# A change to a kernel

A Trainium2 kernel in Tile for eight cores. Each change is traced through the code before it is run; then its result is given, and at the end why.

## The inputs

From the reference program:

~~~python
kernel_name = 'mk_adj_resnorm_d1_adj_r2_e8f7cf'
~~~

The reference program's inputs, by name, type and shape, before any split over the cores:

~~~text
x: bfloat16 [32, 256, 384]
adj: bfloat16 [32, 256, 256]
L0_gnn_wq: bfloat16 [384, 384]
L0_gnn_bq: bfloat16 [384]
L0_gnn_wk: bfloat16 [384, 384]
L0_gnn_bk: bfloat16 [384]
L0_gnn_wv: bfloat16 [384, 384]
L0_gnn_bv: bfloat16 [384]
L0_gnn_wo: bfloat16 [384, 384]
L0_gnn_bo: bfloat16 [384]
L0_gnn_w1: bfloat16 [384, 1536]
L0_gnn_b1: bfloat16 [1536]
L0_gnn_w2: bfloat16 [1536, 384]
L0_gnn_b2: bfloat16 [384]
L0_gnn_alpha1: bfloat16 [384]
L0_gnn_gamma1: bfloat16 [384]
L0_gnn_alpha2: bfloat16 [384]
L0_gnn_gamma2: bfloat16 [384]
~~~

## The kernel

This version passes the check below.

~~~python
import concourse.bass as bass
from concourse import mybir
from concourse.libnrt import PhysicalAddress, get_fabric, logical_to_physical_core_id
BF = mybir.dt.bfloat16
F32 = mybir.dt.float32
ACT = mybir.ActivationFunctionType
ALU = mybir.AluOpType
NB, T, D, H, DH, F = 4, 256, 384, 8, 48, 1536
TOK = NB * T
SCALE = DH ** -0.5
def input_shard_spec():
    c = ("core_a", "core_b", "hbm")
    return {"x": (c, None, None), "adj": (c, None, None)}
def kernel(tc, ins, outs):
    nc = tc.nc
    out = outs[0]
    g = {k[7:]: v for k, v in ins.items() if k.startswith("L0_gnn_")}
    x, adj = ins["x"], ins["adj"]
    xf = x[:, :, :].rearrange("b t d -> (b t) d")
    with (
        tc.sbuf_pool(name="const", bufs=1) as cp,
        tc.sbuf_pool(name="work", bufs=2) as wp,
        tc.psum_pool(name="psA", bufs=2) as psA,
        tc.psum_pool(name="psB", bufs=2) as psB,
        tc.psum_pool(name="psT", bufs=2) as psT,
    ):
        xt = cp.tile([128, 8, D], BF, name="xt")
        wqk = wp.tile([128, 2, 3, D], BF, name="wqk", tag="pT")
        wq, wk = wqk[:, 0], wqk[:, 1]
        wv = cp.tile([128, 3, D], BF, name="wv")
        wo = cp.tile([128, 3, D], BF, name="wo")
        w1 = cp.tile([128, 3, F], BF, name="w1")
        w2 = cp.tile([128, 12, D], BF, name="w2")
        ad = wp.tile([128, NB, 2, T], BF, name="ad", tag="pT")
        R = cp.tile([8, 128], BF, name="R")
        R2 = cp.tile([18, 128], BF, name="R2")
        warm = cp.tile([128, 512], BF, name="warm")
        eps = cp.tile([128, 2], F32, name="eps")
        ident = cp.tile([128, 128], BF, name="ident")
        ones = cp.tile([128, 128], BF, name="ones")
        wqp = cp.tile([128, 3, H, 64], BF, name="wqp")
        wkp = cp.tile([128, 3, H, 64], BF, name="wkp")
        va = cp.tile([128, 8, H, 50], BF, name="va")
        mhalf = cp.tile([128, 2], F32, name="mhalf")
        kw = {k: g[k][:, :].rearrange("(c p) f -> p c f", p=128) for k in ("wq", "wk", "wv", "wo", "w1", "w2")}
        xk = xf.rearrange("(n p) d -> p n d", p=128)
        nc.vector.memset(warm[:], 0.0)
        nc.vector.memset(R[:], 0.0)
        nc.gpsimd.memset(ones[:], 1.0)
        nc.sync.dma_start(out=xt[:, 0:4], in_=xk[:, 0:4])
        nc.scalar.dma_start(out=wq, in_=kw["wq"])
        nc.sync.dma_start(out=wk, in_=kw["wk"])
        nc.gpsimd.affine_select(out=ident[:], in_=ones[:], compare_op=ALU.is_equal, fill=0.0,
                                base=0, pattern=[[-1, 128]], channel_multiplier=1)
        for i, v_ in enumerate(("bq", "bk")):
            nc.scalar.dma_start(out=R[4 * i:4 * i + 4, :].rearrange("q (j e) -> q j e", j=2)[:, :, 0:DH],
                                in_=g[v_][:].rearrange("(q j d) -> q j d", q=4, j=2))
        for (v_, a, n) in (("bv", 8, 3), ("gamma1", 11, 3), ("b1", 14, 12)):
            nc.gpsimd.dma_start(out=R2[a - 8:a - 8 + n, :], in_=g[v_][:].rearrange("(n p) -> n p", p=128))
        nc.sync.dma_start(out=wv[:], in_=kw["wv"])
        nc.sync.dma_start(out=ad[:, 0:2], in_=adj[0:2, :, :].rearrange("b (n p) k -> p b n k", p=128))
        nc.sync.dma_start(out=xt[:, 4:8], in_=xk[:, 4:8])
        nc.sync.dma_start(out=ad[:, 2:4], in_=adj[2:4, :, :].rearrange("b (n p) k -> p b n k", p=128))
        nc.sync.dma_start(out=wo[:], in_=kw["wo"])
        rows = {}
        def load_row(v_):
            t_ = cp.tile([128, D], BF, name="r_" + v_)
            nc.sync.dma_start(out=t_[:], in_=g[v_][:].unsqueeze(0).broadcast_to([128, D]))
            rows[v_] = t_
        for v_ in ("bo", "alpha1", "gamma1", "b2"):
            load_row(v_)
        nc.sync.dma_start(out=w1[:], in_=kw["w1"])
        for v_ in ("alpha2", "gamma2"):
            load_row(v_)
        nc.sync.dma_start(out=w2[:], in_=kw["w2"])
        nc.vector.memset(wqp[:, :, :, DH:64], 0.0)
        nc.vector.memset(wkp[:, :, :, DH:64], 0.0)
        nc.vector.memset(va[:, :, :, DH:DH + 1], 1.0)
        nc.vector.memset(mhalf[:], -0.5)
        nc.vector.memset(eps[:, 0:1], 1e-6)
        nc.vector.memset(eps[:, 1:2], 1e-5)
        nc.vector.tensor_copy(wqp[:, :, :, 0:DH], wq.rearrange("p c (h e) -> p c h e", h=H))
        nc.vector.tensor_copy(wkp[:, :, :, 0:DH], wk.rearrange("p c (h e) -> p c h e", h=H))
        cols = cp.tile([128, 8], F32, name="cols")
        cols2 = cp.tile([128, 18], F32, name="cols2")
        bqs = cp.tile([128, 4], F32, name="bqs")
        bvb = cp.tile([128, 3, 128], BF, name="bvb")
        def warm_up(k):
            pw = psA.tile([128, 2, 512], F32, name="s")
            for i in range(k):
                nc.tensor.matmul(pw[:, i % 2, :], warm[:, 0:128], warm[:], start=True, stop=True)
        def columns1():
            ptr = psT.tile([128, 8], BF, name="tp")
            nc.tensor.transpose(ptr[:], R[:], ident[0:8, 0:8])
            nc.vector.tensor_copy(cols[:], ptr[:])
            nc.vector.tensor_scalar(bqs[:], cols[:, 0:4], SCALE, None, ALU.mult)
        def columns2():
            ptr = psT.tile([128, 18], BF, name="tp")
            nc.tensor.transpose(ptr[:], R2[:], ident[0:18, 0:18])
            nc.vector.tensor_copy(cols2[:], ptr[:])
            nc.vector.tensor_copy(bvb[:], ptr[:, 0:3].unsqueeze(2).broadcast_to([128, 3, 128]))
        qT = wp.tile([128, 4, TOK], BF, name="qT", tag="hT")
        kT = wp.tile([128, 4, TOK], BF, name="kT", tag="hT")
        ea = [cp.tile([128, 2, T], BF, name=f"ea{b}") for b in range(NB)]
        sums = cp.tile([128, 8, H], F32, name="sums")
        xT = [cp.tile([128, 3, 512], BF, name=f"xT{i}") for i in range(2)]
        x1T = [cp.tile([128, 3, 512], BF, name=f"x1T{i}") for i in range(2)]
        x1b = [cp.tile([128, D], BF, name=f"x1b{i}") for i in range(8)]
        xb = [cp.tile([128, D], BF, name=f"xb{i}") for i in range(8)]
        xg = [cp.tile([128, D], BF, name=f"xg{i}") for i in range(8)]
        every = cp.tile([128, 56, D], BF, name="every")
        mine = cp.tile([128, 8, D], BF, name="mine")
        rbo = cp.tile([128, D], BF, name="rbo")
        g1b = cp.tile([128, D], BF, name="g1b")
        def rstd(ssq, n, scale, eps):
            v_ = wp.tile([128, n], F32, name="rv")
            nc.gpsimd.tensor_scalar(v_[:], ssq, scale, eps, ALU.mult, ALU.add)
            r_ = wp.tile([128, n], F32, name="rr")
            nc.gpsimd.tensor_tensor(r_[:], v_[:], mhalf[:, 0:n], ALU.pow)
            return r_
        def rstd_act(ssq, scale, which):
            v_ = wp.tile([128, 1], F32, name="rv")
            nc.scalar.activation(v_[:], ssq, ACT.Sqrt, bias=eps[:, which:which + 1], scale=scale)
            r_ = wp.tile([128, 1], F32, name="rr")
            nc.vector.reciprocal(r_[:], v_[:])
            return r_
        def x_transpose(n):
            pt = psT.tile([128, 3, 128], BF, name="tp")
            for c in range(3):
                nc.tensor.transpose(pt[:, c, :], xt[:, n, c * 128:(c + 1) * 128], ident[:])
            dst = xT[n // 4][:, :, (n % 4) * 128:(n % 4 + 1) * 128]
            if n % 2:
                nc.scalar.copy(dst, pt[:])
            else:
                nc.vector.tensor_copy(dst, pt[:])
        def adj_transpose(b):
            pa = psT.tile([128, 2, 2, 128], BF, name="tp")
            for kt in range(2):
                for qt in range(2):
                    nc.tensor.transpose(pa[:, kt, qt, :], ad[:, b, qt, kt * 128:(kt + 1) * 128], ident[:])
            nc.scalar.activation(ea[b][:], pa[:].rearrange("p k n t -> p k (n t)"), ACT.Exp)
        def qk(hf, pr, evacuate=True):
            ps = psA.tile([128, 2, 512], F32, name="s")
            for i, w_ in enumerate((wqp, wkp)):
                for c in range(3):
                    nc.tensor.matmul(ps[:, i, :], w_[:, c, 2 * pr:2 * pr + 2, :].rearrange("p h e -> p (h e)"),
                                     xT[hf][:, c, :], start=(c == 0), stop=(c == 2))
            if evacuate:
                qk_evacuate(hf, pr, ps)
            return ps
        def qk_evacuate(hf, pr, ps):
            ts = slice(hf * 512, (hf + 1) * 512)
            nc.scalar.activation(qT[:, pr, ts], ps[:, 0, :], ACT.Identity, bias=bqs[:, pr:pr + 1], scale=SCALE)
            nc.vector.tensor_scalar(kT[:, pr, ts], ps[:, 1, :], cols[:, 4 + pr:5 + pr], None, ALU.add)
        def vproj(n):
            ps = psB.tile([128, D], F32, name="mm")
            for c in range(3):
                nc.tensor.matmul(ps[:], xT[n // 4][:, c, (n % 4) * 128:(n % 4 + 1) * 128], wv[:, c, :],
                                 start=(c == 0), stop=(c == 2))
            nc.vector.tensor_copy(va[:, n, :, 0:DH], ps[:].rearrange("p (h e) -> p h e", h=H))
        pTs = {}
        def scores(b, pr):
            if pr == 0:
                pTs[b] = wp.tile([128, H, 2, T], BF, name="pT", tag="pT")
            ps = psA.tile([128, 2, 512], F32, name="s")
            for kt in range(2):
                for j in range(2):
                    nc.tensor.matmul(ps[:, j, kt * 256:(kt + 1) * 256],
                                     kT[64 * j:64 * j + 64, pr, b * T + kt * 128: b * T + kt * 128 + 128],
                                     qT[64 * j:64 * j + 64, pr, b * T:(b + 1) * T], start=True, stop=True)
            e_ = wp.tile([128, 2, 512], BF, name="e_")
            nc.scalar.activation(e_[:], ps[:], ACT.Exp)
            nc.vector.tensor_tensor(pTs[b][:, 2 * pr:2 * pr + 2].rearrange("p j k t -> p j (k t)"), e_[:],
                                    ea[b][:].rearrange("p k t -> p (k t)").unsqueeze(1).broadcast_to([128, 2, 512]),
                                    ALU.mult)
        ctxs, xns = {}, {}
        def pv(n):
            b, qt = n // 2, n % 2
            pc = psB.tile([128, H, 49], F32, name="mm")
            for h in range(H):
                for kt in range(2):
                    nc.tensor.matmul(pc[:, h, :], pTs[b][:, h, kt, qt * 128:(qt + 1) * 128],
                                     va[:, 2 * b + kt, h, 0:49], start=(kt == 0), stop=(kt == 1))
            nc.vector.tensor_copy(sums[:, n, :], pc[:, :, 48])
            rs = wp.tile([128, H], F32, name="rs")
            nc.vector.reciprocal(rs[:], sums[:, n, :])
            ctxs[n] = wp.tile([128, H, DH], BF, name="ctx")
            nc.vector.tensor_tensor(ctxs[n][:], pc[:, :, 0:DH], rs[:].unsqueeze(2).broadcast_to([128, H, DH]), ALU.mult)
        def ctx_transpose(n):
            pt = psT.tile([128, 3, 128], BF, name="tp")
            c2 = ctxs[n][:].rearrange("p h e -> p (h e)")
            for c in range(3):
                nc.tensor.transpose(pt[:, c, :], c2[:, c * 128:(c + 1) * 128], ident[:])
            ctxs[n] = wp.tile([128, 3, 128], BF, name="ctxT")
            nc.scalar.copy(ctxs[n][:], pt[:])
        def wo_norm(n):
            po = psB.tile([128, D], F32, name="mm")
            for c in range(3):
                nc.tensor.matmul(po[:], ctxs[n][:, c, :], wo[:, c, :], start=(c == 0), stop=(c == 2))
            y = wp.tile([128, D], F32, name="y")
            nc.vector.tensor_tensor(y[:], po[:], xb[n][:], ALU.add)
            sq = wp.tile([128, D], BF, name="sq")
            ssq = wp.tile([128, 1], F32, name="ssq")
            nc.scalar.activation(sq[:], y[:], ACT.Square, accum_out=ssq[:])
            r_ = rstd(ssq[:], 1, 1.0 / D, 1e-6)
            xns[n] = wp.tile([128, D], BF, name="xn")
            nc.vector.scalar_tensor_tensor(xns[n][:], y[:], r_[:], rows["alpha1"][:], ALU.mult, ALU.mult)
            nc.gpsimd.tensor_tensor(x1b[n][:], xns[n][:], g1b[:], ALU.add)
        def x1_transpose(n):
            pt = psT.tile([128, 3, 128], BF, name="tp")
            for c in range(3):
                nc.tensor.transpose(pt[:, c, :], xns[n][:, c * 128:(c + 1) * 128], ident[:])
            nc.vector.tensor_tensor(x1T[n // 4][:, :, (n % 4) * 128:(n % 4 + 1) * 128], pt[:],
                                    cols2[:, 3:6].unsqueeze(2).broadcast_to([128, 3, 128]), ALU.add)
        hTs = {}
        def ff1(hf, m2):
            if m2 == 0:
                hTs[hf] = wp.tile([128, 12, 512], BF, name="hT", tag="hT")
            ps = psA.tile([128, 2, 512], F32, name="s")
            for j in range(2):
                m = 2 * m2 + j
                for c in range(3):
                    nc.tensor.matmul(ps[:, j, :], w1[:, c, m * 128:(m + 1) * 128], x1T[hf][:, c, :],
                                     start=(c == 0), stop=(c == 2))
                nc.scalar.activation(hTs[hf][:, m, :], ps[:, j, :], ACT.Silu, bias=cols2[:, 6 + m:7 + m])
        def residual_g(n):
            nc.gpsimd.tensor_tensor(xg[n][:], xt[:, n], rows["gamma2"][:], ALU.add)
        def ff2(n):
            hf, i = n // 4, n % 4
            pz = psB.tile([128, D], F32, name="mm")
            for m in range(12):
                nc.tensor.matmul(pz[:], hTs[hf][:, m, i * 128:(i + 1) * 128], w2[:, m, :], start=(m == 0), stop=(m == 11))
            y2 = wp.tile([128, D], F32, name="y2")
            nc.vector.tensor_tensor(y2[:], pz[:], x1b[n][:], ALU.add)
            sq = wp.tile([128, D], BF, name="sq")
            ssq = wp.tile([128, 1], F32, name="ssq")
            nc.scalar.activation(sq[:], y2[:], ACT.Square, accum_out=ssq[:])
            r_ = rstd_act(ssq[:], 1.0 / D, 0) if hf else rstd(ssq[:], 1, 1.0 / D, 1e-6)
            v1 = wp.tile([128, D], F32, name="v1")
            nc.vector.tensor_tensor(v1[:], y2[:], rows["alpha2"][:], ALU.mult)
            v = wp.tile([128, D], F32, name="v")
            nc.vector.scalar_tensor_tensor(v[:], v1[:], r_[:], xg[n][:], ALU.mult, ALU.add)
            st = wp.tile([128, 6], F32, name="st")
            nc.vector.bn_stats(st[:], v[:])
            mv = wp.tile([128, 2], F32, name="mv")
            nc.vector.bn_aggr(mv[:], st[:])
            r2 = rstd_act(mv[:, 1:2], 1.0, 1) if hf else rstd(mv[:, 1:2], 1, 1.0, 1e-5)
            nc.vector.tensor_scalar(mine[:, n, :], v[:], mv[:, 0:1], r2[:], ALU.subtract, ALU.mult)
        def row_const():
            pr_ = psB.tile([128, D], F32, name="mm")
            for c in range(3):
                nc.tensor.matmul(pr_[:], bvb[:, c, :], wo[:, c, :], start=(c == 0), stop=(c == 2))
            nc.vector.tensor_tensor(rbo[:], pr_[:], rows["bo"][:], ALU.add)
            nc.gpsimd.tensor_tensor(g1b[:], rows["gamma1"][:], rows["b2"][:], ALU.add)
        def residual_b(n):
            nc.gpsimd.tensor_tensor(xb[n][:], xt[:, n], rbo[:], ALU.add)
        steps = """
        WU12 XT0 XT1 XT2 XT3 QC AT0 QK01 S00 QK02 S01 AT1 QK03 S02 VP0 S03 VP1 S10 VP2 S11 VP3 S12 AT2 AT3 S13
        RC RB0 RB1 XT4 XT5 PV0 XT6 PV1 XT7 QK10 CT0 CT1 RB2 RB3 QK11 WO0 S20 WO1 QK12 PV2 S21 PV3 XN0 QK13 XN1
        RB4 RB5 S22 CT2 CT3 VP4 S23 WO2 VP5 WO3 S30 VP6 VP7 S31 RB6 RB7 XN2 S32 XN3 PV4 S33 PV5
        FA00 CT4 CT5 FA01 WO4 WO5 PV6 FA02 PV7 RG0 RG1 XN4 FA03 XN5 CT6 CT7 FA04 WO6 FA05 WO7 RG2 RG3 FB0 XN6 FB1
        XN7 RG4 RG5 FB2 FB3 RG6 RG7 FA10 FA11 FA12 FA13 FA14 FA15 FB4 FB5 FB6 FB7
        """.split()
        def qk_first():
            ps = qk(0, 0, False)
            columns1()
            columns2()
            qk_evacuate(0, 0, ps)
        call = dict(QC=qk_first, WU=warm_up, XT=x_transpose, AT=adj_transpose, QK=qk, S=scores, VP=vproj, PV=pv, CT=ctx_transpose, WO=wo_norm,
                    XN=x1_transpose, FA=ff1, FB=ff2, RC=row_const, RB=residual_b, RG=residual_g)
        def run(names):
            for st_ in names:
                k = st_.rstrip("0123456789")
                arg = st_[len(k):]
                call[k](*([int(arg)] if k == "WU" else (int(c) for c in arg)))
        ov = out[:, :, :].rearrange("(r b) (t p) d -> r p (b t) d", b=NB, p=128)
        fabric = get_fabric()
        pieces = ((0, 4), (4, 6), (6, 7), (7, 8))
        def exchange(cc, which):
            for arm in tc.SwitchCoreId([mybir.EngineType.Pool, mybir.EngineType.SP]):
                rank = arm.logical % 8
                first = arm.logical - rank
                def address(r):
                    return PhysicalAddress.from_phys(logical_to_physical_core_id(first + r, arm.node_id_4),
                                                     node_id=arm.node_id_4)
                def mask(r):
                    me, to = address(r), address(0)
                    return fabric.reachable_engines(me.rid, int(me.se_id), to.rid, int(to.se_id))
                for gi in which:
                    lo, hi = pieces[gi]
                    w = hi - lo
                    if rank:
                        to = address(0)
                        cc.remote_dma(every[:, lo * 7 + (rank - 1) * w: lo * 7 + rank * w, :], mine[:, lo:hi, :],
                                      remote_sem=cc.sems[gi], pid=to.pnc, routing_id=to.rid, dma_engine_mask=mask(rank))
                    else:
                        nc.sync.dma_start(out=ov[0, :, lo:hi], in_=mine[:, lo:hi, :])
                        if gi == 0:
                            cc.wait_entry_barrier(synchronizes=[every[:]])
                        cc.wait_inc(cc.sems[gi], sum(bin(mask(r)).count("1") for r in range(1, 8)), acquire=[every[:]])
                        got = every[:, lo * 7:hi * 7].rearrange("p (r t) d -> p r t d", t=w)
                        for t in range(w):
                            nc.sync.dma_start(out=ov[1:8, :, lo + t].rearrange("r p d -> p r d"), in_=got[:, :, t])
        cut = steps.index("FA12")
        with tc.collective(replica_groups=[list(range(8))], shared_outs=[every[:]], sems=len(pieces)) as cc:
            with tc.manual_schedule(engines={mybir.EngineType.PE}):
                run(steps[:cut])
            exchange(cc, [0])
            with tc.manual_schedule(engines={mybir.EngineType.PE}):
                run(steps[cut:])
            exchange(cc, [1, 2, 3])
~~~

## The check

Each version is built for the chip and then run in the instruction-level simulator with its race detector on. The run must end, and the outputs must be finite and agree with the reference within bounds. A version can fail by a data race, a semaphore race, a deadlock, NaN or inf, wrong values, a read of memory that it has not written, or a refusal by the build. The simulator fills memory that was never written with NaN and refuses most reads of bytes that still belong to an earlier tile. Tile gives a tile its slot at its first write; tiles of one tag take their slots in the order in which the code first writes them, while other ready work may be reordered; a deadlock over slots is found when the kernel is built. The race detector takes semaphore waits and drains, with what follows from them, as order. Queue order serves between TensorE's matmuls and transposes, except in the row-tile case below; on another engine it does not order a compute instruction's write after an earlier compute instruction's read, whatever the distance. It also counts as data races, when nothing orders them, two engines on one PSUM bank and 32-partition quadrant, reads included; two matmuls from different row tiles of one tiling mode into one bank and quadrant; and two Pool instructions in which different Q7 cores both read or both write the same 16 partitions, the cores being counted from each operand's start partition. A wait on an engine's compute instruction covers its earlier compute instructions. Most reads of SBUF or PSUM bytes last written under another tensor's name are refused, padding included.

## Change 1, to the kernel above

~~~diff
--- before.py
+++ after.py
@@ -197,7 +197,7 @@
             po = psB.tile([128, D], F32, name="mm")
             for c in range(3):
                 nc.tensor.matmul(po[:], ctxs[n][:, c, :], wo[:, c, :], start=(c == 0), stop=(c == 2))
-            y = wp.tile([128, D], F32, name="y")
+            y = wp.tile([128, D], BF, name="y")
             nc.vector.tensor_tensor(y[:], po[:], xb[n][:], ALU.add)
             sq = wp.tile([128, D], BF, name="sq")
             ssq = wp.tile([128, 1], F32, name="ssq")
@@ -213,38 +213,42 @@
             nc.vector.tensor_tensor(x1T[n // 4][:, :, (n % 4) * 128:(n % 4 + 1) * 128], pt[:],
                                     cols2[:, 3:6].unsqueeze(2).broadcast_to([128, 3, 128]), ALU.add)
         hTs = {}
-        def ff1(hf, m2):
-            if m2 == 0:
-                hTs[hf] = wp.tile([128, 12, 512], BF, name="hT", tag="hT")
-            ps = psA.tile([128, 2, 512], F32, name="s")
-            for j in range(2):
-                m = 2 * m2 + j
+        def ff1(gr, part):
+            w = 256 if gr else 512
+            k = 1024 // w
+            if part == 0:
+                hTs[gr] = wp.tile([128, 12, w], BF, name="hT", tag="hT")
+            src = x1T[1][:, :, (gr - 1) * 256:gr * 256] if gr else x1T[0][:]
+            ps = psA.tile([128, k, w], F32, name="s")
+            for j in range(k):
+                m = k * part + j
                 for c in range(3):
-                    nc.tensor.matmul(ps[:, j, :], w1[:, c, m * 128:(m + 1) * 128], x1T[hf][:, c, :],
+                    nc.tensor.matmul(ps[:, j, :], w1[:, c, m * 128:(m + 1) * 128], src[:, c],
                                      start=(c == 0), stop=(c == 2))
-                nc.scalar.activation(hTs[hf][:, m, :], ps[:, j, :], ACT.Silu, bias=cols2[:, 6 + m:7 + m])
+                nc.scalar.activation(hTs[gr][:, m, :], ps[:, j, :], ACT.Silu, bias=cols2[:, 6 + m:7 + m])
         def residual_g(n):
             nc.gpsimd.tensor_tensor(xg[n][:], xt[:, n], rows["gamma2"][:], ALU.add)
         def ff2(n):
-            hf, i = n // 4, n % 4
+            residual_g(n)
+            gr, i = (n // 2 - 1, n % 2) if n > 3 else (0, n)
             pz = psB.tile([128, D], F32, name="mm")
             for m in range(12):
-                nc.tensor.matmul(pz[:], hTs[hf][:, m, i * 128:(i + 1) * 128], w2[:, m, :], start=(m == 0), stop=(m == 11))
-            y2 = wp.tile([128, D], F32, name="y2")
+                nc.tensor.matmul(pz[:], hTs[gr][:, m, i * 128:(i + 1) * 128], w2[:, m, :], start=(m == 0), stop=(m == 11))
+            y2 = wp.tile([128, D], BF, name="y2")
             nc.vector.tensor_tensor(y2[:], pz[:], x1b[n][:], ALU.add)
             sq = wp.tile([128, D], BF, name="sq")
             ssq = wp.tile([128, 1], F32, name="ssq")
             nc.scalar.activation(sq[:], y2[:], ACT.Square, accum_out=ssq[:])
-            r_ = rstd_act(ssq[:], 1.0 / D, 0) if hf else rstd(ssq[:], 1, 1.0 / D, 1e-6)
-            v1 = wp.tile([128, D], F32, name="v1")
+            r_ = rstd_act(ssq[:], 1.0 / D, 0) if n > 5 else rstd(ssq[:], 1, 1.0 / D, 1e-6)
+            v1 = wp.tile([128, D], BF, name="v1")
             nc.vector.tensor_tensor(v1[:], y2[:], rows["alpha2"][:], ALU.mult)
-            v = wp.tile([128, D], F32, name="v")
+            v = wp.tile([128, D], BF, name="v")
             nc.vector.scalar_tensor_tensor(v[:], v1[:], r_[:], xg[n][:], ALU.mult, ALU.add)
             st = wp.tile([128, 6], F32, name="st")
             nc.vector.bn_stats(st[:], v[:])
             mv = wp.tile([128, 2], F32, name="mv")
             nc.vector.bn_aggr(mv[:], st[:])
-            r2 = rstd_act(mv[:, 1:2], 1.0, 1) if hf else rstd(mv[:, 1:2], 1, 1.0, 1e-5)
+            r2 = rstd_act(mv[:, 1:2], 1.0, 1) if n > 5 else rstd(mv[:, 1:2], 1, 1.0, 1e-5)
             nc.vector.tensor_scalar(mine[:, n, :], v[:], mv[:, 0:1], r2[:], ALU.subtract, ALU.mult)
         def row_const():
             pr_ = psB.tile([128, D], F32, name="mm")
@@ -256,10 +260,10 @@
             nc.gpsimd.tensor_tensor(xb[n][:], xt[:, n], rbo[:], ALU.add)
         steps = """
         WU12 XT0 XT1 XT2 XT3 QC AT0 QK01 S00 QK02 S01 AT1 QK03 S02 VP0 S03 VP1 S10 VP2 S11 VP3 S12 AT2 AT3 S13
-        RC RB0 RB1 XT4 XT5 PV0 XT6 PV1 XT7 QK10 CT0 CT1 RB2 RB3 QK11 WO0 S20 WO1 QK12 PV2 S21 PV3 XN0 QK13 XN1
-        RB4 RB5 S22 CT2 CT3 VP4 S23 WO2 VP5 WO3 S30 VP6 VP7 S31 RB6 RB7 XN2 S32 XN3 PV4 S33 PV5
-        FA00 CT4 CT5 FA01 WO4 WO5 PV6 FA02 PV7 RG0 RG1 XN4 FA03 XN5 CT6 CT7 FA04 WO6 FA05 WO7 RG2 RG3 FB0 XN6 FB1
-        XN7 RG4 RG5 FB2 FB3 RG6 RG7 FA10 FA11 FA12 FA13 FA14 FA15 FB4 FB5 FB6 FB7
+        RC RB0 RB1 XT4 XT5 PV0 XT6 PV1 XT7 QK10 CT0 CT1 RB2 RB3 QK11 WO0 WO1 PV2 QK12 PV3 XN0 QK13 XN1 CT2 CT3 VP4 WO2
+        VP5 WO3 VP6 VP7 XN2 XN3 FA00 FA01 FA02 FA03 FA04 FA05 RB4 RB5
+        S20 S21 FB0 S22 S23 S30 FB1 PV4 S31 PV5 S32 CT4 FB2 CT5 S33 WO4 PV6 WO5 PV7 FB3 CT6 CT7 RB6 RB7 XN4 XN5 WO6 WO7
+        FA10 FA11 XN6 FA12 XN7 FB4 FB5 FA20 FA21 FA22 FB6 FB7
         """.split()
         def qk_first():
             ps = qk(0, 0, False)
@@ -275,7 +279,7 @@
                 call[k](*([int(arg)] if k == "WU" else (int(c) for c in arg)))
         ov = out[:, :, :].rearrange("(r b) (t p) d -> r p (b t) d", b=NB, p=128)
         fabric = get_fabric()
-        pieces = ((0, 4), (4, 6), (6, 7), (7, 8))
+        pieces = ((0, 2), (2, 4), (4, 5), (5, 6), (6, 7), (7, 8))
         def exchange(cc, which):
             for arm in tc.SwitchCoreId([mybir.EngineType.Pool, mybir.EngineType.SP]):
                 rank = arm.logical % 8
@@ -301,11 +305,9 @@
                         got = every[:, lo * 7:hi * 7].rearrange("p (r t) d -> p r t d", t=w)
                         for t in range(w):
                             nc.sync.dma_start(out=ov[1:8, :, lo + t].rearrange("r p d -> p r d"), in_=got[:, :, t])
-        cut = steps.index("FA12")
+        cut1 = steps.index("XN4")
         with tc.collective(replica_groups=[list(range(8))], shared_outs=[every[:]], sems=len(pieces)) as cc:
-            with tc.manual_schedule(engines={mybir.EngineType.PE}):
-                run(steps[:cut])
-            exchange(cc, [0])
-            with tc.manual_schedule(engines={mybir.EngineType.PE}):
-                run(steps[cut:])
-            exchange(cc, [1, 2, 3])
+            run(steps[:cut1])
+            exchange(cc, [0, 1])
+            run(steps[cut1:])
+            exchange(cc, [2, 3, 4, 5])
~~~

### Trace

1. Diff in order.
 - `wo_norm`: `y` goes from F32 to BF, pool `wp`, tag `y`.
 - `ff1`: signature `(gr, part)`; group 0 is 512 tokens wide, groups 1 and 2 are 256 wide. `hTs[gr]` is in `wp` under tag `hT`; `ps` is in `psA` under name `s`, `[128, k, w]`.
 - `ff2`: calls `residual_g(n)` itself; `gr, i` are new indices; `y2`, `v1`, `v` become BF; the `rstd_act` choice turns on `n > 5`.
 - `steps`: `FA00`..`FA05` move ahead of `S20`..`S33`; `FB0`..`FB3` are interleaved with the scores; the `RG` steps go.
 - `pieces`: four become six, so the collective gets six semaphores.
 - Tail: both `manual_schedule` blocks go, the cut moves to `XN4`, and the exchanges are `[0, 1]` and `[2, 3, 4, 5]`.

2. `y` in BF. `nc.vector.tensor_tensor(y[:], po[:], xb[n][:], ALU.add)` has one PSUM input and an SBUF output, so the narrow PSUM write rule does not apply. `accum_out=ssq[:]` stays F32. The Square and the `scalar_tensor_tensor` read BF from SBUF. Only rounding changes; nothing stops the kernel here.

3. `ff1` shapes. For `gr=0`: w=512, k=2, parts 0 to 5, m=0..11. For `gr=1`: w=256, k=4, parts 0, 1, 2 give m=0..3, 4..7, 8..11, matching `FA10 FA11 FA12`. For `gr=2`, `src` is columns 256:512 of `x1T[1]`, and `FA20 FA21 FA22` cover 12 again. `ps` is 4096 bytes per partition either way, two banks. With w=256 two groups share a bank. Does the second `start=True` damage the first? The first has all three matmuls done by then, and the flag clears bits, not data, as the Trainium skill's PSUM page states. The data of j=0 survives. Tile orders the Silu read of j=0 against the matmul writes of j=1 in that bank.

4. `ff2` indices. n=0..3 give (0, n); n=4,5 give (1, 0),(1, 1); n=6,7 give (2, 0),(2, 1). Slices reach 256 for the last two groups, in bounds. `xg[n]` is written by the inner `residual_g(n)` before `scalar_tensor_tensor` reads it. BN statistics of a BF `v` go to an F32 `st`. Indices are sound.

5. Tag `hT`: who holds the slots? `wp` has `bufs=2`, and the code says
 `qT = wp.tile([128, 4, TOK], BF, name="qT", tag="hT")` and `kT = wp.tile([128, 4, TOK], BF, name="kT", tag="hT")`.
 These are first written by `qk_evacuate` in `QC`, so both slots are filled. `hTs[0]` is the third tile of the tag, first written by the Silu of `FA00`. It must have the slot of `qT` or `kT`, after that tile's last access. Scores read `kT[64 * j:64 * j + 64, pr, ...]` and `qT[...]`, for b up to 3: the last reader is `S33`. Before the change `S33` stood ahead of `FA00`. Now the list runs `XN3 FA00 FA01 FA02 FA03 FA04 FA05 RB4 RB5 S20 ...`. So the first Silu of `FA00` waits for `S33`'s matmuls.

6. Can `S20`..`S33` run first, now that PE order is free? With no `manual_schedule`, ready work may be reordered, so the PE need not stand at `FA00`. But `scores` needs `ps = psA.tile([128, 2, 512], F32, name="s")`, the same tag as `ff1`'s `ps`, with `psA` at `bufs=2`. Tiles of one tag are first written in code order:
 - `FA00` ps takes one slot once the earlier `QK13` and `QK12` tiles are evacuated.
 - `FA01` ps takes the other.
 - `FA02` ps needs `FA00` ps released, which needs both Silu reads of it.
 - `FA03`, `FA04`, `FA05` follow, and only then `S20`'s ps.
 The Silu reads of `FA00` write `hTs[0]`, which has no slot until `S33` has read `qT` and `kT`. `S33`'s ps is behind `S20`'s, which is behind `FA02`'s. The ring is: Silu of `FA00` → slot of `qT`/`kT` → `S33` → psA slot → `FA02` → Silu of `FA00`.

7. Could anything break the ring? A third slot in tag `hT` would, but `wp` is still `bufs=2`. A release of one of `qT`, `kT` before `S20` would, but each is one tile covering all `TOK` tokens, and batches 2 and 3 read both. `FA00` matmuls running early do not help, since they only fill psA. Reordering across the tag `s` is excluded by the first-write order. The ring holds on every schedule.

8. Tag `pT`: `pTs[2]` needs an earlier tile of the tag freed; `PV0`, `PV1`, `PV2`, `PV3` precede `S20`, so batches 0 and 1 are free. That tag adds no second ring.

9. Exchange. `pieces` cover 0..8 with widths 2, 2, 1, 1, 1, 1; piece lo occupies `every[:, lo*7:hi*7]`, the last ending at 56. `cut1` at `XN4` comes after `FB3`, so `mine[:, 0:4]` is written for pieces 0 and 1. The entry barrier is still taken at `gi == 0`, before any wait. Each piece has its own semaphore. These places close.

10. Space. `y`, `y2`, `v1`, `v` shrink, the later `hTs` are smaller than the slot, and no new tag appears. PSUM stays at 4+2+2 banks. No refusal for space shows up ahead of the cycle.

11. Weighing: the slot cycle between tags `hT` and `s` is certain and met while the schedule is formed, before any value is computed. Nothing else found is a fault. The forecast is a deadlock over slots, found when the kernel is built.

Verdict before the run: it deadlocks (chance of passing: 3 in 100).

### Result

The version deadlocked.

~~~text
concourse.bass_interp.DeadlockException: Deadlock detected!
Tile hT_680 (needed by I-685, InstActivation from kernel.py::228) is waiting for a slot of tag 'hT' (without tag= or offset=, a tile's tag is its name) of pool 'work' (bufs=2); all of that tag's slots are held by kT_170, qT_169.
Tile s_699 (needed by I-700, InstMatmult from kernel.py::226) is waiting for a slot of tag 's' (without tag= or offset=, a tile's tag is its name) of pool 'psA' (bufs=2); all of that tag's slots are held by s_681, s_690.
If the tiles on a line above must be live at the same time, raise bufs= for their tag or give some of them another tag.
Core 0, ins I-686, InstMatmult from kernel.py::226 deadlocked waiting for instruction I-685, InstActivation from kernel.py::228 to complete in instruction I-686
Core 0, ins I-687, InstMatmult from kernel.py::226 deadlocked waiting for instruction I-685, InstActivation from kernel.py::228 to complete in instruction I-687
Core 0, ins I-687, InstMatmult from kernel.py::226 deadlocked waiting for instruction I-686, InstMatmult from kernel.py::226 to start in instruction I-687
Core 0, ins I-688, InstMatmult from kernel.py::226 deadlocked waiting for instruction I-687, InstMatmult from kernel.py::226 to start in instruction I-688
Core 0, ins I-689, InstActivation from kernel.py::228 deadlocked waiting for instruction I-688, InstMatmult from kernel.py::226 to complete in instruction I-689
Core 0, ins I-689, InstActivation from kernel.py::228 deadlocked waiting for instruction I-685, InstActivation from kernel.py::228 to start in instruction I-689
Core 0, ins I-696, InstMatmult from kernel.py::226 deadlocked waiting for instruction I-695, InstMatmult from /op
~~~

## Trying a fix

Steps 5 and 6 found this fault. `hT_680`, needed by Silu I-685, is `hTs[0]`, refused by `qT_169` and `kT_170`; `s_699`, needed by matmul I-700, is the tile of `FA02`, refused by `s_681` and `s_690` of `FA00` and `FA01`. `hTs[0]` needs storage outside their tag.

~~~diff
--- before.py
+++ after.py
@@ -218,5 +218,5 @@
             k = 1024 // w
             if part == 0:
-                hTs[gr] = wp.tile([128, 12, w], BF, name="hT", tag="hT")
+                hTs[gr] = (wp if gr else cp).tile([128, 12, w], BF, name="hT", tag="hT")
             src = x1T[1][:, :, (gr - 1) * 256:gr * 256] if gr else x1T[0][:]
             ps = psA.tile([128, k, w], F32, name="s")
~~~

`hTs[0]` now has 12288 bytes of its own in `const`, so `FA00` drains before `S20`. The two `work` slots shrink to 8192 bytes each; the net cost is 4096 bytes per partition, less than the 6144 that the four BF tiles save. `hTs[1]` and `hTs[2]` follow `S33` in code order, so they close no ring. The remaining risks are a fault hidden behind the build, in the free PE order or six semaphores, and BF rounding. Chance of passing: 77 in 100.

The patched version passed the check.

The pass confirms that storage of its own for `hTs[0]` cures the cycle, adding no order, and that the six pieces and the free PE order hold in the simulator; it was not run on a chip. No part of the change is given up; the cost is 4096 bytes per partition. "`hTs[0]` needs storage outside their tag" is too narrow: a third slot of the tag would break the ring too, as step 7 says.

## Why change 1 failed

Tile gives a slot at the first write, and tiles of one tag are first written in code order. So work on a later tile cannot free a slot for an earlier tile of its tag, even with the PE order free. The rule comes from the check's text; the message shows both tags full. In the kernel before the change `S33` stood before `FA00`, so the last reads of `qT` and `kT` came ahead of the first write of `hTs[0]`.

On a chip. The build stops while the instructions are being ordered, so no program exists and nothing reaches a chip.

The trace in hindsight. Steps 5 to 7 decided it: the holders of `hT`, the first-write order of `s` and the ring hold. Step 3 holds too: where two groups share a bank, the code issues the three matmuls of j=0 first, and Tile orders the Silu that reads j=0 against the matmuls of j=1. The patched version keeps the six pieces, the BF tiles and the cut at `XN4`, so its pass settles those doubts for the simulator.

To carry over. When a step list is reordered, check for each tag whether a new tile's first write now precedes the last read of the tiles holding its slots, and whether those reads need slots of another tag queued behind it.
